# A change to a kernel

A Trainium2 kernel in raw Bass. Each change is traced through the code before it is run; then its result is given, and at the end why.

## The inputs

The reference program's inputs, by name, type and shape:

~~~text
L0_attn_x: float32 [8, 512, 128]
L0_attn_Wq: float32 [128, 128]
L0_attn_bq: float32 [128]
L0_attn_Wk: float32 [128, 128]
L0_attn_bk: float32 [128]
L0_attn_Wv: float32 [128, 128]
L0_attn_bv: float32 [128]
L0_attn_gamma: float32 [128]
L0_attn_beta: float32 [128]
L0_ffn_ln_scale: float32 [128]
L0_ffn_ln_bias: float32 [128]
L0_ffn_attn_w: float32 [128, 128]
L0_ffn_attn_b: float32 [128]
L0_ffn_gate_w: float32 [8, 128]
L0_ffn_w1: float32 [8, 128, 512]
L0_ffn_b1: float32 [8, 512]
L0_ffn_w2: float32 [8, 512, 128]
L0_ffn_b2: float32 [8, 128]
L0_ffn_next_w: float32 [128, 128]
L0_ffn_next_b: float32 [128]
~~~

## The kernel

This version passes the check below. Parts that the changes do not touch are left out, as marked.

~~~python
from contextlib import ExitStack
import concourse.bass as bass
from concourse import mybir
F32 = mybir.dt.float32
BF16 = mybir.dt.bfloat16
I32 = mybir.dt.int32
ALU = mybir.AluOpType
ACT = mybir.ActivationFunctionType
AX = mybir.AxisListType
P = 128
B, T, C = 8, 512, 128
HEADS, DH = 16, 8
E, HID = 8, 512
MB = 2
NT = B * T // P
TB = T // P
STEPS = B // MB
MT = NT // MB
GROUPS = ((0, 2 * TB), (2 * TB, NT - 2 * TB))
EC = T // 2
HC = HID // P
G = 4
NG = HEADS // G
PARTS = 3
VW = DH + 1
SPLIT = PARTS * PARTS * DH
MROW = SPLIT
BIG = 2.0 ** 100
SCALE = float(DH) ** -0.5
RSQRT_SEED = 0x5F3759DF
TOP12 = -4096
class Tokens:
    def __init__(self, eng):
        self.eng, self.counts = eng, {}
    def next(self, sem, n=1):
        key = id(sem)
        count = self.counts.get(key, (sem, 0))[1] + n
        self.counts[key] = (sem, count)
        return count
    def settle(self):
        for sem, count in self.counts.values():
            self.eng.sem_inc(sem, -count)
        self.counts = {}
def rsqrt_newton(link, dve, y, t, a, steps):
    link(dve.tensor_scalar(t.bitcast(I32), a.bitcast(I32), 1, None, ALU.logical_shift_right))
    link(dve.tensor_scalar(y.bitcast(I32), t.bitcast(I32), -1, RSQRT_SEED, ALU.mult, ALU.add))
    for _ in range(steps):
        link(dve.tensor_tensor(t, y, y, ALU.mult))
        link(dve.tensor_tensor(t, t, a, ALU.mult))
        link(dve.tensor_scalar(t, t, -0.5, 1.5, ALU.mult, ALU.add))
        link(dve.tensor_tensor(y, y, t, ALU.mult))
def row_sum(link, add, total, s16, s8, s4, s2, src):
    link(add(s16, src[:, :, 0:16], src[:, :, 16:32], ALU.add))
    for k in range(2, 8):
        link(add(s16, s16, src[:, :, 16 * k:16 * k + 16], ALU.add))
    v = s16.rearrange("p n (a b l) -> p n a b l", a=2, b=2)
    link(add(s8, v[:, :, :, 0, :], v[:, :, :, 1, :], ALU.add))
    link(add(s4, s8[:, :, 0, :], s8[:, :, 1, :], ALU.add))
    v = s4.rearrange("p n (a b) -> p n a b", b=2)
    link(add(s2, v[:, :, :, 0], v[:, :, :, 1], ALU.add))
    link(add(total, s2[:, :, 0], s2[:, :, 1], ALU.add))
def build(nc, x, wq, wk, wv, wattn, wnext, w1, w2, cols, rows, out):
    with ExitStack() as ctx:
        build_program(nc, ctx, x, wq, wk, wv, wattn, wnext, w1, w2, cols, rows, out)
def build_program(nc, ctx, x, wq, wk, wv, wattn, wnext, w1, w2, cols, rows, out):
    def sb(name, shape, dt=F32, where=ctx):
        return where.enter_context(nc.sbuf_tensor(name, shape, dt))
    def sem(name):
        return ctx.enter_context(nc.semaphore(name))
    x_tiles = x.rearrange("b (n p) c -> p (b n) c", p=P)
    out_tiles = out.rearrange("b (n p) c -> p (b n) c", p=P)
    parts_dram = nc.dram_tensor("parts_scratch", (B, 2, PARTS, DH, HEADS, T), BF16, kind="Internal").ap()
    mask_dram = nc.dram_tensor("mask_scratch", (NT, P), BF16, kind="Internal").ap()
    x_all = sb("x_all", [P, NT, C])
    xn_all = sb("xn_all", [P, NT, C])
    gate_all = sb("gate_all", [P, NT, C])
    v_all = sb("v_all", [P, NT, HEADS * VW])
    zero_all = sb("zero_all", [P, NT])
    live_all = sb("live_all", [P, NT])
    ones_b = sb("ones_b", [PARTS, T], BF16)
    ident = sb("ident", [P, P])
    ident_b = sb("ident_b", [P, P], BF16)
    causal = sb("causal", [P, P], BF16)
    causalT = sb("causalT", [P, P], BF16)
    rows_sb = sb("rows_sb", [P, 4, C])
    banks = ctx.enter_context(nc.psum_tensor("banks", [P, 8, 512], F32))
    with ExitStack() as one:
        def s1(name, shape, dt=F32):
            return sb(name, shape, dt, one)
        wq_sb, wk_sb, wv_sb = s1("wq_sb", [P, C]), s1("wk_sb", [P, C]), s1("wv_sb", [P, C])
        wattn_sb, wnext_sb = s1("wattn_sb", [P, C]), s1("wnext_sb", [P, C])
        w1_sb = s1("w1_sb", [P, E, HID])
        w2_sb = s1("w2_sb", [P, E, HC, C])
        cols_sb = s1("cols_sb", [P, cols.shape[1]])
        bq, bk, ln_scale, ln_bias, attn_b = (cols_sb[:, k:k + 1] for k in range(5))
        b2 = [cols_sb[:, 5 + e:6 + e] for e in range(E)]
        b1 = [[cols_sb[:, 5 + E + HC * e + j:6 + E + HC * e + j] for j in range(HC)] for e in range(E)]
# ... lines 98 to 100 left out
        bias_rows = s1("bias_rows", [P, 2, C], BF16)
        s16, s8, s4 = s1("s16", [P, NT, 16]), s1("s8", [P, NT, 2, 4]), s1("s4", [P, NT, 4])
        s2 = s1("s2", [P, NT, 2])
        win = s1("win", [P, NT, 4])
        small = s1("small", [P, 16, NT])
        cen = s1("cen", [P, NT, C])
        work = s1("work", [P, NT, C])
        quo = s1("quo", [P, TB, C])
        qhi = s1("qhi", [P, TB, C])
        qlo = s1("qlo", [P, TB, C])
        xn_st = s1("xn_st", [P, STEPS, TB, C])
        xl_st = s1("xl_st", [P, STEPS, TB, C])
        norm2 = s1("norm2", [P, STEPS, 2, TB])
        xnT = s1("xnT", [P, 2, T])
        xlT = s1("xlT", [P, T])
        xaP = s1("xaP", [P, T])
        xaT = s1("xaT", [P, T])
        hid = s1("hid", [P, 2, HC, EC])
# ... lines 119 to 121 left out
        parts = s1("parts", [P, 2, PARTS, T], BF16)
        gel = s1("gel", [P, T])
        tah = s1("tah", [P, T])
        mask_b = s1("mask_b", [P, NT], BF16)
        maskT = s1("maskT", [NT, P], BF16)
        TRX, TRL, QB, KB, VB, XB, H0B = range(7)
        x_in = [sem(f"x_in{k}") for k in range(len(GROUPS))]
        rows_in, bias_ready = sem("rows_in"), sem("bias_ready")
        var_ready, pool_self = sem("var_ready"), sem("pool_self")
        w_in, w_ffn_in = sem("w_in"), sem("w_ffn_in")
        blank, consts = sem("blank"), sem("consts")
        dve_self, act_self = sem("dve_self"), sem("act_self")
        xn_ready, sums_ready = sem("xn_ready"), sem("sums_ready")
        xl_ready, xn_kept = sem("xl_ready"), [sem(f"xn_kept{n}") for n in range(STEPS)]
        keep_ready = sem("keep_ready")
        norm_free = sem("norm_free")
        trx_done, trl_done = sem("trx_done"), sem("trl_done")
        q_done, k_done, v_done = sem("q_done"), sem("k_done"), sem("v_done")
        xa_done, h_done, eo_done, next_done = sem("xa_done"), sem("h_done"), sem("eo_done"), sem("next_done")
        xnT_ready, xlT_ready = sem("xnT_ready"), sem("xlT_ready")
        split_ready, mid_ready = sem("split_ready"), sem("mid_ready")
        xaP_ready, hid_ready, eoT_ready = sem("xaP_ready"), sem("hid_ready"), sem("eoT_ready")
        tah_ready, vb_free = sem("tah_ready"), sem("vb_free")
        rest_ready, low_ready = sem("rest_ready"), sem("low_ready")
        xaT_ready, gate_done = sem("xaT_ready"), sem("gate_done")
        parts_out = [sem("q_parts_out"), sem("k_parts_out")]
        mask_ready, maskT_done, maskT_ready, mask_out = (sem(n) for n in (
# ... lines 149 to 166 left out
        with nc.Block() as block:
            @block.sync
            def _(sp):
                for k, (t0, n) in enumerate(GROUPS):
                    sp.dma_start(x_all[:, t0:t0 + n, :], x_tiles[:, t0:t0 + n, :]).then_inc(x_in[k], 16)
                    if k == 0:
                        sp.dma_start(rows_sb[:, :, :],
                                     rows.unsqueeze(0).broadcast_to([P, 4, C])).then_inc(rows_in, 16)
                    if k == 1:
                        for dst, src in ((wq_sb, wq), (wk_sb, wk), (wattn_sb, wattn), (wv_sb, wv), (wnext_sb, wnext)):
                            sp.dma_start(dst[:, :], src).then_inc(w_in, 16)
                        sp.dma_start(cols_sb[:, :], cols).then_inc(w_in, 16)
# ... lines 179 to 181 left out
                with sp.Fori(0, MB) as m:
                    tok = Tokens(sp)
                    for n in range(STEPS):
                        sp.wait_ge(keep_ready, tok.next(keep_ready))
                        sp.dma_start(xn_all[:, bass.ds(m * MT + TB * n, TB), :], xn_st[:, n]).then_inc(xn_kept[n], 16)
                        for o in range(2):
                            sp.wait_ge(low_ready, tok.next(low_ready))
                            for k in range(PARTS):
                                dst = parts_dram[bass.ds(m * STEPS + n, 1), o, k].rearrange("b d h t -> (b h) d t")
                                sp.dma_start(dst, parts[:, o, k, :]).then_inc(parts_out[o], 16)
                    tok.settle()
                sp.wait_ge(maskT_ready, 1)
                sp.dma_start(mask_dram, maskT[:, :]).then_inc(mask_out, 16)
                sp.wait_ge(mask_out, 16)
            @block.gpsimd
            def _(pool):
                pool.memset(ident[:, :], 0.0).then_inc(blank, 1)
                pool.memset(ident_b[:, :], 0.0).then_inc(blank, 1)
                pool.memset(causal[:, :], 0.0).then_inc(blank, 1)
# ... lines 201 to 204 left out
                pool.wait_ge(blank, 7)
                for t in (ident, ident_b):
                    pool.affine_select(out=t[:, :], in_=t[:, :], compare_op=ALU.not_equal, fill=1.0, base=0,
                                       pattern=[[-1, P]], channel_multiplier=1).then_inc(blank, 1)
# ... lines 209 to 213 left out
                pool.wait_ge(blank, 12)
                pool.sem_inc(consts, 2)
                pool.sem_inc(gate_done, 1)
                chain = [0]
                def link(ins):
                    chain[0] += 1
                    ins.then_inc(pool_self, 1)
                    pool.wait_ge(pool_self, chain[0])
# ... lines 222 to 227 left out
                for p in range(PARTS):
                    on_p = slice(32 * p, 32 * p + 1)
                    link(pool.tensor_copy(bias_rows[on_p, :, :], bias_part[on_p, p]))
                pool.sem_inc(bias_ready, 1)
                pool.wait_ge(x_in[1], 16)
                variances(link, pool, GROUPS[1])
                pool.sem_inc(var_ready, 1)
                def rows3(t):
                    return t[:, :].rearrange("p (n c) -> p n c", c=C)
                def attended_rows(tok, n):
                    pool.wait_ge(xaP_ready, tok.next(xaP_ready))
                    pool.tensor_tensor(xaT[:, :], xaP[:, :], xnT[:, n % 2, :], ALU.add).then_inc(xaT_ready, 1)
                def gate(tok, m, n):
                    pool.wait_ge(tah_ready, tok.next(tah_ready))
                    pool.tensor_tensor(tah[:, :], tah[:, :], gel[:, :], ALU.mult).then_inc(blank, 1)
                    pool.wait_ge(blank, 1)
                    pool.sem_inc(blank, -1)
                    pool.tensor_tensor(gate_all[:, bass.ds(m * (STEPS * TB) + n * TB, TB), :],
                                       rows3(tah), rows3(gel), ALU.add).then_inc(gate_done, 1)
                pool.sem_inc(blank, -12)
                with pool.Fori(0, MB) as m:
                    tok = Tokens(pool)
                    for n in range(STEPS):
                        if n > 0:
                            attended_rows(tok, n)
                        for o in range(2):
                            pool.wait_ge(split_ready, tok.next(split_ready))
                            pool.tensor_tensor(rest[:, o, :], full[:, o, :], parts[:, o, 0, :],
                                               ALU.subtract).then_inc(rest_ready, 1)
                        if n == 0:
                            attended_rows(tok, n)
                        else:
                            gate(tok, m, n - 1)
                        for o in range(2):
                            pool.wait_ge(mid_ready, tok.next(mid_ready))
                            pool.tensor_tensor(parts[:, o, 2, :], rest[:, o, :], parts[:, o, 1, :],
                                               ALU.subtract).then_inc(low_ready, 1)
                    gate(tok, m, STEPS - 1)
                    tok.settle()
            @block.vector
            def _(dve):
                chain = [0]
                def link(ins):
                    chain[0] += 1
                    ins.then_inc(dve_self, 1)
                    dve.wait_ge(dve_self, chain[0])
                tt = dve.tensor_tensor
                def roots(group):
                    at = slice(group[0], group[0] + group[1])
                    a_, y_, t_, s_, sh_, sl_, r_, nr_, rem_ = (v[:, at] for v in (a, y, t, s, sh, sl, r, nr, rem))
                    rsqrt_newton(link, dve, y_, t_, a_, 3)
                    link(tt(s_, a_, y_, ALU.mult))
                    link(dve.tensor_scalar(sh_.bitcast(I32), s_.bitcast(I32), TOP12, None, ALU.bitwise_and))
                    link(tt(sl_, s_, sh_, ALU.subtract))
                    link(tt(t_, sh_, sh_, ALU.mult))
                    link(tt(rem_, a_, t_, ALU.subtract))
                    link(tt(t_, sh_, sl_, ALU.mult))
                    link(dve.scalar_tensor_tensor(out=rem_, in0=t_, scalar=-2.0, in1=rem_, op0=ALU.mult, op1=ALU.add))
                    link(tt(t_, sl_, sl_, ALU.mult))
                    link(tt(rem_, rem_, t_, ALU.subtract))
                    link(tt(t_, rem_, y_, ALU.mult))
                    link(dve.scalar_tensor_tensor(out=s_, in0=t_, scalar=0.5, in1=s_, op0=ALU.mult, op1=ALU.add))
                    link(dve.tensor_scalar(sh_.bitcast(I32), s_.bitcast(I32), TOP12, None, ALU.bitwise_and))
                    link(tt(sl_, s_, sh_, ALU.subtract))
                    link(dve.reciprocal(r_, s_))
                    link(dve.tensor_scalar(nr_, r_, -1.0, None, ALU.mult))
                def quotients(m, n):
                    tiles = slice(m * MT + TB * n, m * MT + TB * n + TB)
                    cu, wu = cen[:, tiles, :], work[:, tiles, :]
                    link(tt(quo[:, :, :], cu, r[:, tiles].unsqueeze(2).broadcast_to([P, TB, C]), ALU.mult))
                    link(dve.tensor_scalar(qhi[:, :, :].bitcast(I32), quo[:, :, :].bitcast(I32), TOP12, None, ALU.bitwise_and))
                    link(tt(qlo[:, :, :], quo[:, :, :], qhi[:, :, :], ALU.subtract))
                    if m > 0:
                        dve.wait_ge(norm_free, n + 1)
                        dve.wait_ge(xn_kept[n], 16)
                    for in0, by, in1, op, dst in (
                            (qhi, sh, cu, ALU.subtract, wu), (qlo, sh, wu, ALU.add, wu),
                            (qhi, sl, wu, ALU.add, wu), (qlo, sl, wu, ALU.add, wu),
                            (wu, nr, quo, ALU.add, xn_st[:, n])):
                        for k in range(TB):
                            at = m * MT + TB * n + k
                            ins = dve.scalar_tensor_tensor(out=dst[:, k, :], in0=in0[:, k, :], scalar=by[:, at:at + 1],
                                                           in1=in1[:, k, :], op0=ALU.mult, op1=op)
                        link(ins)
                    dve.sem_inc(xn_ready, 1)
                    dve.sem_inc(keep_ready, 1)
                def second_roots(group):
                    at = slice(group[0], group[0] + group[1])
                    link(dve.tensor_scalar(v2[:, at], var[:, at], 1.0 / C, None, ALU.mult))
                    link(tt(v2[:, at], v2[:, at], r[:, at], ALU.mult))
                    link(tt(v2[:, at], v2[:, at], r[:, at], ALU.mult))
                    link(dve.tensor_scalar(v2[:, at], v2[:, at], 1e-5, None, ALU.add))
                    rsqrt_newton(link, dve, y2[:, at], t[:, at], v2[:, at], 3)
                def sums(m, n):
                    tiles = slice(m * MT + TB * n, m * MT + TB * n + TB)
                    row_sum(link, tt, rem[:, tiles], s16[:, tiles, :], s8[:, tiles, :, :], s4[:, tiles, :],
                            s2[:, tiles, :], xn_st[:, n])
                    link(dve.scalar_tensor_tensor(out=norm2[:, n, 1], in0=rem[:, tiles], scalar=-1.0 / C,
                                                  in1=y2[:, tiles], op0=ALU.mult, op1=ALU.mult))
                    link(dve.tensor_copy(norm2[:, n, 0], y2[:, tiles]))
                    dve.sem_inc(sums_ready, 1)
                    link(dve.tensor_scalar(zero_all[:, tiles], rem[:, tiles], 0.0, None, ALU.is_equal))
                dve.wait_ge(x_in[0], 16)
                variances(link, dve, GROUPS[0])
                roots(GROUPS[0])
                quotients(0, 0)
                second_roots(GROUPS[0])
                sums(0, 0)
                quotients(0, 1)
                sums(0, 1)
                dve.wait_ge(var_ready, 1)
                roots(GROUPS[1])
                quotients(0, 2)
                second_roots(GROUPS[1])
                sums(0, 2)
                quotients(0, 3)
                sums(0, 3)
                for n in range(STEPS):
                    quotients(1, n)
                    sums(1, n)
                link(dve.tensor_scalar(live_all[:, :], zero_all[:, :], -1.0, 1.0, ALU.mult, ALU.add))
                dve.tensor_scalar(mask_b[:, :], zero_all[:, :], -BIG, None, ALU.mult).then_inc(mask_ready, 1)
            @block.scalar
            def _(act):
                act.wait_ge(w_in, 16 * 6)
                act.wait_ge(consts, 1)
                act.sem_inc(vb_free, 1)
                act.sem_inc(parts_out[0], 16 * PARTS)
                act.sem_inc(parts_out[1], 16 * PARTS)
                with act.Fori(0, MB) as m:
                    tok = Tokens(act)
                    def second_norm(n):
                        act.wait_ge(sums_ready, tok.next(sums_ready))
                        for k in range(TB):
                            ins = act.activation(xl_st[:, n, k, :], xn_st[:, n, k, :], ACT.Identity,
                                                 bias=norm2[:, n, 1, k:k + 1], scale=norm2[:, n, 0, k:k + 1])
                        ins.then_inc(xl_ready, 1)
                    def norm_out(n):
                        act.wait_ge(trx_done, tok.next(trx_done))
                        act.activation(xnT[:, n % 2, :], banks[:, TRX, :], ACT.Copy).then_inc(xnT_ready, 1)
                    def second_out():
                        act.wait_ge(trl_done, tok.next(trl_done))
                        act.activation(xlT[:, :], banks[:, TRL, :], ACT.Identity, bias=ln_bias,
                                       scale=ln_scale).then_inc(xlT_ready, 1)
                    def product_out():
                        act.wait_ge(xa_done, tok.next(xa_done))
                        act.activation(xaP[:, :], banks[:, XB, :], ACT.Identity, bias=attn_b).then_inc(xaP_ready, 1)
                    def gelu_out(n):
                        act.wait_ge(next_done, tok.next(next_done))
                        act.wait_ge(gate_done, tok.next(gate_done))
                        act.activation(gel[:, :], banks[:, VB, :], ACT.Gelu).then_inc(act_self, 1)
                        act.wait_ge(act_self, tok.next(act_self))
                        act.sem_inc(vb_free, 1)
                        if n + 1 < STEPS:
                            product_out()
                        act.activation(tah[:, :], gel[:, :], ACT.Tanh, scale=0.5).then_inc(tah_ready, 1)
                    norm_out(0)
                    for n in range(STEPS):
                        for o, bias, done in ((0, bq, q_done), (1, bk, k_done)):
                            act.wait_ge(done, tok.next(done))
                            act.wait_ge(parts_out[o], tok.next(parts_out[o], 16 * PARTS))
                            act.activation(full[:, o, :], banks[:, QB + o, :], ACT.Relu, bias=bias)
                            act.activation(parts[:, o, 0, :], banks[:, QB + o, :], ACT.Relu,
                                           bias=bias).then_inc(split_ready, 1)
                        act.wait_ge(v_done, tok.next(v_done))
                        at = bass.ds(m * (STEPS * TB) + n * TB, TB)
                        act.activation(v_all[:, at, :].rearrange("p n (h w) -> p n h w", w=VW)[:, :, :, 0:DH],
                                       banks[:, VB, :].rearrange("p (n h d) -> p n h d", n=TB, d=DH),
                                       ACT.Relu).then_inc(vb_free, 1)
                        if n == 0:
                            second_norm(0)
                            second_out()
                            product_out()
                        for h in range(2):
                            bank = H0B if h == 0 else QB
                            for j in range(HC):
                                if j % 2 == 0:
                                    act.wait_ge(h_done, tok.next(h_done))
                                ins = act.activation(hid[:, h, j, :],
                                                     banks[:, bank + j // 2, EC * (j % 2):EC * (j % 2) + EC],
                                                     ACT.Gelu, bias=b1[2 * n + h][j])
                            ins.then_inc(hid_ready, 1)
                            act.wait_ge(rest_ready, tok.next(rest_ready))
                            act.activation(parts[:, h, 1, :], rest[:, h, :], ACT.Copy).then_inc(mid_ready, 1)
                        if n + 1 < STEPS:
                            second_norm(n + 1)
                        act.wait_ge(eo_done, tok.next(eo_done))
                        for h in range(2):
                            ins = act.activation(eoT[:, EC * h:EC * h + EC], banks[:, XB, EC * h:EC * h + EC],
                                                 ACT.Identity, bias=b2[2 * n + h])
                        ins.then_inc(eoT_ready, 1)
                        if n + 1 < STEPS:
                            second_out()
                            norm_out(n + 1)
                        gelu_out(n)
                    tok.settle()
                act.wait_ge(maskT_done, 1)
                act.activation(maskT[:, :], banks[:, TRX, :].bitcast(BF16)[0:NT, 0:P],
                               ACT.Copy).then_inc(maskT_ready, 1)
            @block.tensor
            def _(pe):
                mm = pe.matmul
                pe.wait_ge(w_in, 16 * 6)
                pe.wait_ge(consts, 2)
                with pe.Fori(0, MB) as m:
                    tok = Tokens(pe)
                    def transposes(n, ready, rows_u, bank, done):
                        pe.wait_ge(ready, tok.next(ready))
                        for k in range(TB):
                            ins = pe.transpose(banks[:, bank, P * k:P * k + P], rows_u[:, n, k, :], ident[:, :])
                        ins.then_inc(done, 1)
                    def normed(n):
                        transposes(n, xn_ready, xn_st, TRX, trx_done)
                    def second_normed(n):
                        transposes(n, xl_ready, xl_st, TRL, trl_done)
                    def attn_product():
                        pe.wait_ge(xlT_ready, tok.next(xlT_ready))
                        mm(banks[:, XB, :], wattn_sb[:, :], xlT[:, :], start=True, stop=True).then_inc(xa_done, 1)
                    def bias_first(row):
                        mm(banks[:, VB, :], ones_p[:, :], bias_rows[:, row:row + 1, :].broadcast_to([P, TB, C]),
                           start=True, stop=False)
                    def next_product():
                        pe.wait_ge(eoT_ready, tok.next(eoT_ready))
                        bias_first(1)
                        for k in range(TB):
                            ins = mm(banks[:, VB, P * k:P * k + P], eoT[:, P * k:P * k + P], wnext_sb[:, :],
                                     start=False, stop=(k == TB - 1))
                        ins.then_inc(next_done, 1)
                    normed(0)
                    for n in range(STEPS):
                        xT = xnT[:, n % 2, :]
                        pe.wait_ge(xnT_ready, tok.next(xnT_ready))
                        mm(banks[:, QB, :], wq_sb[:, :], xT, start=True, stop=True).then_inc(q_done, 1)
                        mm(banks[:, KB, :], wk_sb[:, :], xT, start=True, stop=True).then_inc(k_done, 1)
                        pe.wait_ge(vb_free, tok.next(vb_free))
                        if n == 0:
                            pe.wait_ge(bias_ready, 1)
                        bias_first(0)
                        for k in range(TB):
                            ins = mm(banks[:, VB, P * k:P * k + P], xT[:, P * k:P * k + P], wv_sb[:, :],
                                     start=False, stop=(k == TB - 1))
                        ins.then_inc(v_done, 1)
                        if n == 0:
                            second_normed(0)
                            attn_product()
                        pe.wait_ge(xaT_ready, tok.next(xaT_ready))
                        if n == 0:
                            pe.wait_ge(w_ffn_in, 32)
                        for h in range(2):
                            bank = H0B if h == 0 else QB
                            if h == 1:
                                pe.wait_ge(vb_free, tok.next(vb_free))
                            for j in range(HC):
                                ins = mm(banks[:, bank + j // 2, EC * (j % 2):EC * (j % 2) + EC],
                                         w1_sb[:, 2 * n + h, P * j:P * j + P], xaT[:, EC * h:EC * h + EC],
                                         start=True, stop=True)
                                if h == 0 and j == 0:
                                    ins.then_inc(norm_free, 1)
                                if j % 2 == 1:
                                    ins.then_inc(h_done, 1)
                        for h in range(2):
                            pe.wait_ge(hid_ready, tok.next(hid_ready))
                            for j in range(HC):
                                ins = mm(banks[:, XB, EC * h:EC * h + EC], w2_sb[:, 2 * n + h, j, :],
                                         hid[:, h, j, :], start=(j == 0), stop=(j == HC - 1))
                        ins.then_inc(eo_done, 1)
                        if n + 1 < STEPS:
                            second_normed(n + 1)
                            normed(n + 1)
                        next_product()
                        if n + 1 < STEPS:
                            attn_product()
                    tok.settle()
                pe.wait_ge(mask_ready, 1)
                pe.transpose(banks[:, TRX, :].bitcast(BF16)[0:NT, 0:P], mask_b[:, :],
                             ident_b[:, :]).then_inc(maskT_done, 1)
    with ExitStack() as two:
        def s2b(name, shape, dt=F32):
            return sb(name, shape, dt, two)
        STACK = MROW + 1 + PARTS
        UNIT_DMAS = 16 * (PARTS + 3)
        SCHUNKS = ([(3, (h,)) for h in range(G)] + [(2, (h,)) for h in range(G)]
                   + [(1, (0, 1)), (1, (2, 3)), (0, (0, 1)), (0, (2, 3))])
        KCHUNKS = [(TB - 1 - q, heads) for q, heads in SCHUNKS]
        NCH, RING = len(SCHUNKS), 3
        assert NCH % RING == 0
        PT0 = [sum(G * (T - P * i) for i in range(k)) for k in range(TB + 1)]
        qx = s2b("qx", [P, NG, G, T], BF16)
        kx = s2b("kx", [P, NG, G, T], BF16)
        vg = s2b("vg", [P, NG, TB, G * VW])
        pt = s2b("pt", [P, PT0[TB]])
        mx = s2b("mx", [P, 2, G, TB])
        mneg = s2b("mneg", [P, 2, G * TB])
# ... lines 521 to 543 left out
        ot_done, ots_ready, otr_done = sem("ot_done"), sem("ots_ready"), sem("otr_done")
        dve_self, act_self, pool_self = sem("dve_self2"), sem("act_self2"), sem("pool_self2")
        mx_ready, stats_ready, res_free, out_ready, out_stored, out_free = (sem(n) for n in (
            "mx_ready", "stats_ready", "res_free", "out_ready", "out_stored", "out_free"))
        with nc.Block() as block:
            @block.sync
            def _(sp):
# ... lines 551 to 565 left out
                def maxima(tok, g):
                    sp.wait_ge(mT_ready, tok.next(mT_ready))
                    sp.dma_start(qx[MROW + 1:STACK, g].rearrange("p h (n t) -> p (h n) t", t=P),
                                 mT[:, g % 2, :]).then_inc(mrow_in[g % 2], 16)
                def batch(b, first, last):
                    tok = Tokens(sp)
                    for g in range(NG):
                        if g > 0 and not last:
# ... lines 574 to 582 left out
                    if last:
                        store(tok, b)
                    tok.settle()
                def store(tok, b):
                    sp.wait_ge(out_ready, tok.next(out_ready))
                    sp.dma_start(out_tiles[:, bass.ds(b * TB, TB), :], mixed[:, :, :]).then_inc(out_stored, 16)
                    sp.wait_ge(out_stored, tok.next(out_stored, 16))
                    sp.sem_inc(out_free, 1)
                sp.dma_start(qx[MROW:MROW + 1].rearrange("p g h t -> p (g h) t"),
                             ones_b[0:1, :].unsqueeze(1).broadcast_to([1, HEADS, T])).then_inc(ones_in, 16)
                sp.dma_start(kx[MROW + 1:STACK].rearrange("p g h t -> p (g h) t"),
                             ones_b[:, :].unsqueeze(1).broadcast_to([PARTS, HEADS, T])).then_inc(ones_in, 16)
                for g in range(NG):
                    load(0, g)
                tok = Tokens(sp)
                maxima(tok, 0)
                tok.settle()
                batch(0, True, False)
                with sp.Fori(1, B - 1) as b:
                    batch(b, False, False)
                batch(B - 1, False, True)
            @block.gpsimd
            def _(pool):
                pool.sem_inc(out_free, 1)
                tt = pool.tensor_tensor
                def link(ins):
                    ins.then_inc(pool_self, 1)
                    pool.wait_ge(pool_self, 1)
                    pool.sem_inc(pool_self, -1)
                def maxima(tok, u):
                    pool.wait_ge(mx_ready, tok.next(mx_ready))
                    part = [mparts[:, u % 2, p] for p in range(PARTS)]
                    link(pool.tensor_scalar(mneg[:, 0], mx[:, u % 2].rearrange("p h n -> p (h n)"), -1.0, None, ALU.mult))
                    link(pool.tensor_copy(part[0], mneg[:, 0]))
                    link(tt(mneg[:, 1], mneg[:, 0], part[0], ALU.subtract))
                    link(pool.tensor_copy(part[1], mneg[:, 1]))
                    tt(part[2], mneg[:, 1], part[1], ALU.subtract).then_inc(mparts_ready, 1)
                def mix_out(tok, b):
# ... lines 621 to 629 left out
                    link(tt(mix[:, 1], mix[:, 0], y.unsqueeze(2).broadcast_to([P, TB, C]), ALU.mult))
                    pool.sem_inc(res_free, 1)
                    link(tt(mix[:, 0], mix[:, 1], half[:, 0:1, :].broadcast_to([P, TB, C]), ALU.mult))
                    link(tt(mix[:, 1], mix[:, 0], half[:, 1:2, :].broadcast_to([P, TB, C]), ALU.add))
# ... lines 634 to 636 left out
                def batch(b, first, last):
                    tok = Tokens(pool)
                    for g in range(NG):
                        if not (last and g >= NG - 2):
                            maxima(tok, g + 2)
                        if g == 1 and not first:
                            mix_out(tok, b - 1)
                    if last:
                        mix_out(tok, b)
                    tok.settle()
                tok = Tokens(pool)
                for u in range(2):
                    maxima(tok, u)
                tok.settle()
                batch(0, True, False)
                with pool.Fori(1, B - 1) as b:
                    batch(b, False, False)
                batch(B - 1, False, True)
            @block.vector
            def _(dve):
                chain = [0]
                def link(ins):
                    chain[0] += 1
                    ins.then_inc(dve_self, 1)
                    dve.wait_ge(dve_self, chain[0])
                def unlink():
                    dve.sem_inc(dve_self, -chain[0])
                    chain[0] = 0
                tt = dve.tensor_tensor
                def chunk(tok, u, c):
# ... lines 667 to 672 left out
                    if c + 1 < len(SCHUNKS):
                        ins.then_inc(s_free, 1)
                    else:
                        link(ins)
                        dve.sem_inc(s_free, 1)
                        dve.sem_inc(mx_ready, 1)
                def attended(tok, b, g):
                    dve.wait_ge(otr_done, tok.next(otr_done))
                    v = banks[:, MISC, :].rearrange("p (n j w) -> p n j w", n=TB, j=G)
                    link(dve.reciprocal(rec[:, :, :], v[:, :, :, DH]))
                    live = live_all[:, bass.ds(b * TB, TB)].unsqueeze(2).broadcast_to([P, TB, G])
                    link(tt(rec[:, :, :], rec[:, :, :], live, ALU.mult))
                    link(tt(att[:, :, G * DH * g:G * DH * (g + 1)].rearrange("p n (j d) -> p n j d", d=DH),
                            v[:, :, :, 0:DH], rec[:, :, :].unsqueeze(3).broadcast_to([P, TB, G, DH]), ALU.mult))
                    dve.sem_inc(misc_free, 1)
                def batch_stats(tok, b, piece):
                    if piece == 0:
# ... lines 690 to 699 left out
                    if piece == 3:
                        link(dve.tensor_scalar(seed[:, 0], aggr[:, :, 1], 1e-8, None, ALU.add))
                        rsqrt_newton(link, dve, seed[:, 1], bits[:, :], seed[:, 0], 0)
                        dve.sem_inc(stats_ready, 1)
                def batch(b, first, last):
                    tok = Tokens(dve)
                    for g in range(NG):
                        for c in range(NCH):
# ... lines 708 to 721 left out
                    unlink()
                    tok.settle()
                link(dve.tensor_scalar(half[:, :, :], rows_sb[:, 2:4, :], 0.5, None, ALU.mult))
                link(dve.memset(banks[:, OT, :], 0.0))
# ... lines 726 to 739 left out
            def _(act):
                def maxima(tok, u):
                    act.wait_ge(mt_done, tok.next(mt_done))
                    act.activation(mT[:, u % 2, :], banks[:, MISC, :].bitcast(BF16)[0:PARTS * G * TB, 0:P],
                                   ACT.Copy).then_inc(act_self, 1)
                    act.wait_ge(act_self, tok.next(act_self))
                    act.sem_inc(mT_ready, 1)
                    act.sem_inc(misc_free, 1)
                def output(tok):
                    act.wait_ge(ot_done, tok.next(ot_done))
                    act.activation(ots[:, :], banks[:, OT, :], ACT.Copy).then_inc(ots_ready, 1)
                def weights(k, h0, nh):
                    n = T - P * k
                    return pt[:, PT0[k] + h0 * n:PT0[k] + (h0 + nh) * n]
                def batch(b, first, last):
                    tok = Tokens(act)
                    for g in range(NG):
                        for j, (k, heads) in enumerate(KCHUNKS):
# ... lines 758 to 760 left out
                            act.activation(weights(k, heads[0], len(heads)),
                                           banks[:, ST0 + j % RING, 0:(T - P * k) * len(heads)],
                                           ACT.Exp, scale=SCALE).then_inc(exp_done, 1)
                            if j == 2 and not (first and g == 0):
                                output(tok)
# ... lines 766 to 780 left out
            def _(pe):
                mm = pe.matmul
                def chunk(tok, u, c):
                    q, heads = SCHUNKS[c]
                    g, w = u % NG, P * (q + 1)
                    pe.wait_ge(s_free, tok.next(s_free))
                    for i, h in enumerate(heads):
                        o = banks[:, S0 + c % RING, w * i:w * i + w]
                        mm(o, qx[0:MROW + 1, g, h, P * q:P * q + P], kx[0:MROW + 1, g, h, 0:w], start=True, stop=False)
                        ins = mm(o[:, w - P:w], ident_b[:, :], causal[:, :], start=False, stop=True)
                    ins.then_inc(s_done, 1)
                def maxima(tok, u):
                    pe.wait_ge(mparts_ready, tok.next(mparts_ready))
                    pe.wait_ge(misc_free, tok.next(misc_free))
                    pe.transpose(banks[:, MISC, :].bitcast(BF16)[0:PARTS * G * TB, 0:P],
                                 mparts[:, u % 2].rearrange("p a b -> p (a b)"), ident_b[:, :]).then_inc(mt_done, 1)
                def keys(tok, g, j, behind):
                    k, heads = KCHUNKS[j]
                    n = T - P * k
                    pe.wait_ge(exp_done, tok.next(exp_done))
                    for i, h in enumerate(heads):
                        o = banks[:, ST0 + j % RING, n * i:n * i + n]
                        ins = mm(o, kx[0:STACK, g, h, P * k:P * k + P], qx[0:STACK, g, h, P * k:T],
                                 start=True, stop=False)
                        if j == 3 and i == 0 and behind:
                            ins.then_inc(slot_free[(g - 1) % NG], 1)
                        ins = mm(o[:, 0:P], ident_b[:, :], causalT[:, :], start=False, stop=True)
                    ins.then_inc(st_done, 1)
                def values(g, k):
                    n = T - P * k
                    for h in range(G):
                        ins = mm(banks[32 * h:32 * h + VW, OT, P * k:T], vg[:, g, k, VW * h:VW * h + VW],
                                 pt[:, PT0[k] + h * n:PT0[k] + h * n + n], start=(k == 0), stop=(k == TB - 1),
                                 skip_group_check=True)
                    ins.then_inc(ot_done if k == TB - 1 else p_free, 1)
                def outputs(tok):
                    pe.wait_ge(ots_ready, tok.next(ots_ready))
                    pe.wait_ge(misc_free, tok.next(misc_free))
                    for k in range(TB):
                        ins = pe.transpose(banks[:, MISC, P * k:P * k + P], ots[:, P * k:P * k + P], ident[:, :])
                    ins.then_inc(otr_done, 1)
# ... lines 822 to 863 left out
_COLS = ["L0_attn_bq", "L0_attn_bk", "L0_ffn_ln_scale", "L0_ffn_ln_bias", "L0_ffn_attn_b"]
_ROWS = ["L0_attn_bv", "L0_ffn_next_b", "L0_attn_gamma", "L0_attn_beta"]
def kernel(**inputs):
# ... lines 867 to 881 left out
    for name, v in arrays.items():
        v = np.ascontiguousarray(v)
        maps[f"in_{name}_dram"] = v
        args.append(nc.dram_tensor(f"in_{name}_dram", v.shape, mybir.dt.from_np(v.dtype), kind="ExternalInput").ap())
    args.append(nc.dram_tensor("out_0_dram", (B, T, C), F32, kind="ExternalOutput").ap())
# ... lines 887 to 890 left out
~~~

## The check

Each version is built for the chip and then run in the instruction-level simulator with its race detector on. The run must end, and the outputs must be finite and agree with the reference within bounds. A version can fail by a data race, a semaphore race, a deadlock, NaN or inf, wrong values, a read of memory that it has not written, or a refusal by the build. The simulator fills memory that was never written with NaN and refuses most reads of bytes that still belong to an earlier tile.

## Change 1, to the kernel above

~~~diff
--- before.py
+++ after.py
@@ -16,7 +16,7 @@
 TB = T // P
 STEPS = B // MB
 MT = NT // MB
-GROUPS = ((0, 2 * TB), (2 * TB, NT - 2 * TB))
+GROUPS = ((0, 3 * TB), (3 * TB, NT - 3 * TB))
 EC = T // 2
 HC = HID // P
 G = 4
@@ -248,15 +248,12 @@
                 with pool.Fori(0, MB) as m:
                     tok = Tokens(pool)
                     for n in range(STEPS):
-                        if n > 0:
-                            attended_rows(tok, n)
+                        attended_rows(tok, n)
                         for o in range(2):
                             pool.wait_ge(split_ready, tok.next(split_ready))
                             pool.tensor_tensor(rest[:, o, :], full[:, o, :], parts[:, o, 0, :],
                                                ALU.subtract).then_inc(rest_ready, 1)
-                        if n == 0:
-                            attended_rows(tok, n)
-                        else:
+                        if n > 0:
                             gate(tok, m, n - 1)
                         for o in range(2):
                             pool.wait_ge(mid_ready, tok.next(mid_ready))
@@ -333,18 +330,19 @@
                 quotients(0, 0)
                 second_roots(GROUPS[0])
                 sums(0, 0)
-                quotients(0, 1)
-                sums(0, 1)
+                for n in range(1, STEPS - 1):
+                    quotients(0, n)
+                    sums(0, n)
                 dve.wait_ge(var_ready, 1)
                 roots(GROUPS[1])
-                quotients(0, 2)
+                quotients(0, STEPS - 1)
                 second_roots(GROUPS[1])
-                sums(0, 2)
-                quotients(0, 3)
-                sums(0, 3)
+                sums(0, STEPS - 1)
                 for n in range(STEPS):
                     quotients(1, n)
                     sums(1, n)
+                dve.sem_inc(xn_ready, 1)
+                dve.sem_inc(sums_ready, 1)
                 link(dve.tensor_scalar(live_all[:, :], zero_all[:, :], -1.0, 1.0, ALU.mult, ALU.add))
                 dve.tensor_scalar(mask_b[:, :], zero_all[:, :], -BIG, None, ALU.mult).then_inc(mask_ready, 1)
             @block.scalar
@@ -354,34 +352,38 @@
                 act.sem_inc(vb_free, 1)
                 act.sem_inc(parts_out[0], 16 * PARTS)
                 act.sem_inc(parts_out[1], 16 * PARTS)
+                def second_norm(tok, n):
+                    act.wait_ge(sums_ready, tok.next(sums_ready))
+                    for k in range(TB):
+                        ins = act.activation(xl_st[:, n, k, :], xn_st[:, n, k, :], ACT.Identity,
+                                             bias=norm2[:, n, 1, k:k + 1], scale=norm2[:, n, 0, k:k + 1])
+                    ins.then_inc(xl_ready, 1)
+                def norm_out(tok, n):
+                    act.wait_ge(trx_done, tok.next(trx_done))
+                    act.activation(xnT[:, n % 2, :], banks[:, TRX, :], ACT.Copy).then_inc(xnT_ready, 1)
+                def second_out(tok):
+                    act.wait_ge(trl_done, tok.next(trl_done))
+                    act.activation(xlT[:, :], banks[:, TRL, :], ACT.Identity, bias=ln_bias,
+                                   scale=ln_scale).then_inc(xlT_ready, 1)
+                def product_out(tok):
+                    act.wait_ge(xa_done, tok.next(xa_done))
+                    act.activation(xaP[:, :], banks[:, XB, :], ACT.Identity, bias=attn_b).then_inc(xaP_ready, 1)
+                def gelu_out(tok):
+                    act.wait_ge(next_done, tok.next(next_done))
+                    act.wait_ge(gate_done, tok.next(gate_done))
+                    act.activation(gel[:, :], banks[:, VB, :], ACT.Gelu).then_inc(act_self, 1)
+                    act.wait_ge(act_self, tok.next(act_self))
+                    act.sem_inc(vb_free, 1)
+                    product_out(tok)
+                    act.activation(tah[:, :], gel[:, :], ACT.Tanh, scale=0.5).then_inc(tah_ready, 1)
+                tok = Tokens(act)
+                norm_out(tok, 0)
+                second_norm(tok, 0)
+                second_out(tok)
+                product_out(tok)
+                tok.settle()
                 with act.Fori(0, MB) as m:
                     tok = Tokens(act)
-                    def second_norm(n):
-                        act.wait_ge(sums_ready, tok.next(sums_ready))
-                        for k in range(TB):
-                            ins = act.activation(xl_st[:, n, k, :], xn_st[:, n, k, :], ACT.Identity,
-                                                 bias=norm2[:, n, 1, k:k + 1], scale=norm2[:, n, 0, k:k + 1])
-                        ins.then_inc(xl_ready, 1)
-                    def norm_out(n):
-                        act.wait_ge(trx_done, tok.next(trx_done))
-                        act.activation(xnT[:, n % 2, :], banks[:, TRX, :], ACT.Copy).then_inc(xnT_ready, 1)
-                    def second_out():
-                        act.wait_ge(trl_done, tok.next(trl_done))
-                        act.activation(xlT[:, :], banks[:, TRL, :], ACT.Identity, bias=ln_bias,
-                                       scale=ln_scale).then_inc(xlT_ready, 1)
-                    def product_out():
-                        act.wait_ge(xa_done, tok.next(xa_done))
-                        act.activation(xaP[:, :], banks[:, XB, :], ACT.Identity, bias=attn_b).then_inc(xaP_ready, 1)
-                    def gelu_out(n):
-                        act.wait_ge(next_done, tok.next(next_done))
-                        act.wait_ge(gate_done, tok.next(gate_done))
-                        act.activation(gel[:, :], banks[:, VB, :], ACT.Gelu).then_inc(act_self, 1)
-                        act.wait_ge(act_self, tok.next(act_self))
-                        act.sem_inc(vb_free, 1)
-                        if n + 1 < STEPS:
-                            product_out()
-                        act.activation(tah[:, :], gel[:, :], ACT.Tanh, scale=0.5).then_inc(tah_ready, 1)
-                    norm_out(0)
                     for n in range(STEPS):
                         for o, bias, done in ((0, bq, q_done), (1, bk, k_done)):
                             act.wait_ge(done, tok.next(done))
@@ -394,10 +396,6 @@
                         act.activation(v_all[:, at, :].rearrange("p n (h w) -> p n h w", w=VW)[:, :, :, 0:DH],
                                        banks[:, VB, :].rearrange("p (n h d) -> p n h d", n=TB, d=DH),
                                        ACT.Relu).then_inc(vb_free, 1)
-                        if n == 0:
-                            second_norm(0)
-                            second_out()
-                            product_out()
                         for h in range(2):
                             bank = H0B if h == 0 else QB
                             for j in range(HC):
@@ -409,17 +407,15 @@
                             ins.then_inc(hid_ready, 1)
                             act.wait_ge(rest_ready, tok.next(rest_ready))
                             act.activation(parts[:, h, 1, :], rest[:, h, :], ACT.Copy).then_inc(mid_ready, 1)
-                        if n + 1 < STEPS:
-                            second_norm(n + 1)
+                        second_norm(tok, (n + 1) % STEPS)
                         act.wait_ge(eo_done, tok.next(eo_done))
                         for h in range(2):
                             ins = act.activation(eoT[:, EC * h:EC * h + EC], banks[:, XB, EC * h:EC * h + EC],
                                                  ACT.Identity, bias=b2[2 * n + h])
                         ins.then_inc(eoT_ready, 1)
-                        if n + 1 < STEPS:
-                            second_out()
-                            norm_out(n + 1)
-                        gelu_out(n)
+                        second_out(tok)
+                        norm_out(tok, (n + 1) % STEPS)
+                        gelu_out(tok)
                     tok.settle()
                 act.wait_ge(maskT_done, 1)
                 act.activation(maskT[:, :], banks[:, TRX, :].bitcast(BF16)[0:NT, 0:P],
@@ -429,20 +425,25 @@
                 mm = pe.matmul
                 pe.wait_ge(w_in, 16 * 6)
                 pe.wait_ge(consts, 2)
+                def transposes(tok, n, ready, rows_u, bank, done):
+                    pe.wait_ge(ready, tok.next(ready))
+                    for k in range(TB):
+                        ins = pe.transpose(banks[:, bank, P * k:P * k + P], rows_u[:, n, k, :], ident[:, :])
+                    ins.then_inc(done, 1)
+                def normed(tok, n):
+                    transposes(tok, n, xn_ready, xn_st, TRX, trx_done)
+                def second_normed(tok, n):
+                    transposes(tok, n, xl_ready, xl_st, TRL, trl_done)
+                def attn_product(tok):
+                    pe.wait_ge(xlT_ready, tok.next(xlT_ready))
+                    mm(banks[:, XB, :], wattn_sb[:, :], xlT[:, :], start=True, stop=True).then_inc(xa_done, 1)
+                tok = Tokens(pe)
+                normed(tok, 0)
+                second_normed(tok, 0)
+                attn_product(tok)
+                tok.settle()
                 with pe.Fori(0, MB) as m:
                     tok = Tokens(pe)
-                    def transposes(n, ready, rows_u, bank, done):
-                        pe.wait_ge(ready, tok.next(ready))
-                        for k in range(TB):
-                            ins = pe.transpose(banks[:, bank, P * k:P * k + P], rows_u[:, n, k, :], ident[:, :])
-                        ins.then_inc(done, 1)
-                    def normed(n):
-                        transposes(n, xn_ready, xn_st, TRX, trx_done)
-                    def second_normed(n):
-                        transposes(n, xl_ready, xl_st, TRL, trl_done)
-                    def attn_product():
-                        pe.wait_ge(xlT_ready, tok.next(xlT_ready))
-                        mm(banks[:, XB, :], wattn_sb[:, :], xlT[:, :], start=True, stop=True).then_inc(xa_done, 1)
                     def bias_first(row):
                         mm(banks[:, VB, :], ones_p[:, :], bias_rows[:, row:row + 1, :].broadcast_to([P, TB, C]),
                            start=True, stop=False)
@@ -453,7 +454,6 @@
                             ins = mm(banks[:, VB, P * k:P * k + P], eoT[:, P * k:P * k + P], wnext_sb[:, :],
                                      start=False, stop=(k == TB - 1))
                         ins.then_inc(next_done, 1)
-                    normed(0)
                     for n in range(STEPS):
                         xT = xnT[:, n % 2, :]
                         pe.wait_ge(xnT_ready, tok.next(xnT_ready))
@@ -467,9 +467,6 @@
                             ins = mm(banks[:, VB, P * k:P * k + P], xT[:, P * k:P * k + P], wv_sb[:, :],
                                      start=False, stop=(k == TB - 1))
                         ins.then_inc(v_done, 1)
-                        if n == 0:
-                            second_normed(0)
-                            attn_product()
                         pe.wait_ge(xaT_ready, tok.next(xaT_ready))
                         if n == 0:
                             pe.wait_ge(w_ffn_in, 32)
@@ -491,14 +488,13 @@
                                 ins = mm(banks[:, XB, EC * h:EC * h + EC], w2_sb[:, 2 * n + h, j, :],
                                          hid[:, h, j, :], start=(j == 0), stop=(j == HC - 1))
                         ins.then_inc(eo_done, 1)
-                        if n + 1 < STEPS:
-                            second_normed(n + 1)
-                            normed(n + 1)
+                        second_normed(tok, (n + 1) % STEPS)
+                        normed(tok, (n + 1) % STEPS)
                         next_product()
-                        if n + 1 < STEPS:
-                            attn_product()
+                        attn_product(tok)
                     tok.settle()
                 pe.wait_ge(mask_ready, 1)
+                pe.wait_ge(xnT_ready, 1)
                 pe.transpose(banks[:, TRX, :].bitcast(BF16)[0:NT, 0:P], mask_b[:, :],
                              ident_b[:, :]).then_inc(maskT_done, 1)
     with ExitStack() as two:
~~~

### Trace

1. Hunks, in order.
- `GROUPS` moves from tiles 0..7 and 8..31 to tiles 0..11 and 12..31.
- GpSimd: `attended_rows(tok, n)` comes first for every n. It touches `xaP`, `xnT`, `xaT`, `xaP_ready` and `xaT_ready`.
- VectorE: steps (0,1) and (0,2) precede `var_ready`. Step (0,3) follows it. `xn_ready` and `sums_ready` each get one extra increment.
- ScalarE: helpers take `tok`. A prologue handles step 0, and the loop runs `(n + 1) % STEPS` without guards.
- TensorE: the same prologue and wrap, touching TRX, TRL and XB. `pe.wait_ge(xnT_ready, 1)` precedes the mask transpose.

2. Groups. NT = 32 and TB = 4. Steps (0,0), (0,1), (0,2) use tiles 0..11, all in group 0. Step (0,3) uses 12..15, after `roots(GROUPS[1])`. `second_roots(GROUPS[1])` still precedes `sums(0, 3)`. Does GpSimd's variance over group 1 collide with VectorE's sums in `s16`, `s8`, `s4`, `s2`? VectorE slices stay below tile 12 until `dve.wait_ge(var_ready, 1)`, and group 1 starts at 12. The body of `variances` is left out; its calls pass the group, and the printed slices are disjoint.

3. Counts of `xn_ready`. VectorE adds 8 in `quotients` and 1 extra, giving 9. TensorE takes 1 in the prologue and 4 per trip, giving 9. `sums_ready` is likewise 9 against 1 + 4 + 4. In trip m = 0, n = 3 the wait is for 4 after the prologue's subtraction of 1, which is the fifth increment, from (1,0). That is the data `xn_st[:, 0]` the wrap wants. In m = 1, n = 3 the wait meets the extra increment, and `xn_st[:, 0]` still holds (1,0), written and finite.

4. Other counts. `xl_ready`, `xlT_ready`, `trx_done`, `trl_done` and `xa_done` are all produced 9 times and consumed 1 + 4 + 4. `xnT_ready` is produced 9 times; the loop takes 8, and one remains for the new wait. `xaP_ready` is produced 9 times and GpSimd takes 8, leaving 1 that nobody waits for afterwards.

5. Can the wrap at m = 0, n = 3 deadlock? ScalarE's `second_norm(tok, 0)` needs `sums(1, 0)`, which needs `norm_free` >= 1 and `xn_kept[0]` >= 16. `norm_free` reaches 1 at m = 0, n = 0. The SP queue issues `xn_kept[0]` after the first `keep_ready`, before any `low_ready` wait. Both come long before n = 3. The (1,0) quotients need nothing from GpSimd's last `gate`.

6. Last trip. VectorE finishes (1,3) on `norm_free` >= 4, given by the first FFN matmul of m = 0, n = 3, before the wrap there. The extra increments follow. At m = 1, n = 3 ScalarE passes `second_norm`, then TensorE does `second_normed`, `normed`, `next_product` and `attn_product`. ScalarE's `second_out`, `norm_out`, Gelu and `product_out` each follow their producer. The XB product is issued after `xlT_ready`, which ScalarE gives before Gelu. No cycle appears.

7. Prologue chain: TensorE transpose 0, ScalarE `norm_out`, `second_norm` on `sums_ready`, TensorE `second_normed`, ScalarE `second_out`, `attn_product`, `product_out`. None waits for GpSimd beyond `consts`, given earlier. GpSimd's first `attended_rows(tok, 0)` then proceeds; ScalarE's `split_ready` does not depend on it, and FFN1 finds `xaT_ready`.

8. GpSimd used to read `xnT[:, 0, :]` at n = 0 after two `split_ready` waits. Now `xaP_ready` covers it. Is `xnT` written by then? `norm_out(tok, 0)` is issued before `product_out` on ScalarE, whose queue is strict FIFO. Moreover the product chain passes TensorE: in `normed`/`second_normed` order, `xlT` and `xaP` come from later activations, each held until TensorE answered. For step (1,0), `norm_out` precedes the `act_self` wait on Gelu, and `product_out` follows it. The xaP increment therefore stands behind the xnT write in both cases.

9. Overwrites. `xnT` slot 0 is rewritten at m = 0, n = 3; its readers at n = 2 were TensorE's products and GpSimd's `attended_rows`, closed by the `xaT_ready` wait before the later `trx_done`. `xaP` is rewritten after `xa_done`, issued after TensorE's `xaT_ready` wait for that step. `xaT` for (1,0) is written after `xaP_ready`, behind `attn_product`, which follows every FFN1 matmul; the Trainium skill's TensorE page says matmuls complete in program order.

10. Is `xn_st[:, n]` or `norm2` overwritten early? `norm_free` n+1 follows `xaT_ready` for step n, hence `xaP`, `xlT` and `second_norm(n)`. `normed(n)` precedes it on TensorE. For slot 0 both reads are in the prologue. `xn_kept` covers the DMA read. `xl_st[:, 0]` is rewritten at m = 0, n = 3, long after its TRL transpose.

11. PSUM. TRL is rewritten after the previous `xlT_ready`; TRX after the step's `xnT_ready`. XB at n = 3 is written after `eoT_ready`, so the eoT reads are over. In the next trip, w2 matmuls into XB wait for `hid_ready`, which ScalarE gives after `product_out`. QB and KB in m = 1 are written after both `hid_ready` waits of n = 3. The mask transpose writes TRX, which the final `norm_out` may still be reading: `pe.wait_ge(xnT_ready, 1)` closes this, because the settled value is 0 until that ninth increment.

12. Subtractions. Does `settle` race with early increments? After the wrap, ScalarE may raise `xnT_ready` to 5 before TensorE subtracts 4, and TensorE may raise `q_done` to 5 before ScalarE subtracts 4. The consumer's wait for 4 was already met by ordered increments, its subtraction is relative, and its next wait for 1 follows on its own queue. Either order ends at 1, with one producing engine. The old code had this shape in `xn_ready` against VectorE and in `trx_done` at the trip boundary, so it is not a new kind of overlap.

13. Names: `tok` in `next_product` resolves to the loop's object at call time; moved helpers take it as argument. `bias_first` is untouched. No new operand or buffer arises.

14. Weighing: every wait counted above has its increment, and dummy work in the last trip reads written data. The riskiest new access is the mask transpose into TRX beside the extra `norm_out`, closed by `pe.wait_ge(xnT_ready, 1)`; next is GpSimd's earlier `xnT` read. The remaining doubt is the semaphore overlap of step 12 and the unseen `variances`. A pass is expected.

Verdict before the run: it passes the check (chance of passing: 88 in 100).

### Result

The version passed the check.

## Why change 1 passed

A near version failed with a data race:

~~~text
PsumBankConflict: PSUM bank conflict (core 0): PE WRITE(banks) and the earlier Activation READ(banks) both use PSUM bank 0, partitions 0-31, and nothing orders them: the earlier instruction is Activation instruction #212 and engine PE is only synchronized with Activation instructions through #211.
Prior Instruction I-1530 : ACT Activation wait:S[trx_done]>=4 out=[dt.float32@xnT_set:[[1024, 128], [1, 512]]] in=[dt.float32@banks_set:[[4096, 128], [1, 512]], 0, 1, 0] func=ActivationFunctionType.Copy  update:S[xnT_ready]++1
[cut]
~~~

From that version to this one:

~~~diff
--- before.py
+++ after.py
@@ -495,4 +495,5 @@
                     tok.settle()
                 pe.wait_ge(mask_ready, 1)
+                pe.wait_ge(xnT_ready, 1)
                 pe.transpose(banks[:, TRX, :].bitcast(BF16)[0:NT, 0:P], mask_b[:, :],
                              ident_b[:, :]).then_inc(maskT_done, 1)
~~~

The change wraps the loop with `norm_out(tok, (n + 1) % STEPS)`. At m = 1, n = 3 ScalarE therefore reads bank TRX once more, and no later trip uses that `xnT`.

After the loop TensorE writes the same bank in `pe.transpose(banks[:, TRX, :].bitcast(BF16)[0:NT, 0:P], mask_b[:, :], ...)`. `mask_ready` comes from VectorE and says nothing of ScalarE's read. In the kernel before the change the last `norm_out` was the one for n = 3, and TensorE's own `xnT_ready` wait at n = 3 covered it.

ScalarE raises `xnT_ready` 9 times: 1 in the prologue and 8 in the loop. TensorE's loop consumes and settles 8, so `pe.wait_ge(xnT_ready, 1)` passes only after the ninth, the extra read.

The near version lacks only that line. Its message names the Activation read with `wait:S[trx_done]>=4`, output `xnT_set` and update `xnT_ready`, against a TensorE write in PSUM bank 0, with TensorE synchronized only through #211 while the read is #212. The PE instruction is not printed; it is likely the mask transpose. The code decides that nothing orders the pair, and the Trainium skill's PSUM page makes a TensorE write against a ScalarE read in one bank and quadrant a collision.

The trace in hindsight. The forecast was right. Step 11 decided it: it found the extra `norm_out` beside the mask transpose and the wait that closes it, and step 4 supplied the count, 9 increments with 8 taken and 1 left. Recounted, the 9 for `xn_ready` (8 + 1), the 9 for `sums_ready` and the 8 of 9 for `xaP_ready` hold. Step 2 leaned partly on `variances`, whose body is left out. The pass settles, for the simulator, the doubts named in step 14: the overlap of increments with `settle` in step 12 and the scratch slices in step 2. The earlier `xnT` read on GpSimd, step 8, also ran clean there. Chip behaviour: not run.

To carry over. When a software pipeline is wrapped so that its last trip does unused work, count each ready semaphore to the end. Check that the next writer of every bank that the extra work reads is ordered after that read, as the mask transpose here is by its wait for the leftover increment.
